# Expert-tile phase rewritten from runtime loops to a full unroll on all engines, with new slot numbering, prologue and wait placement

A Trainium2 kernel in raw Bass, reviewed for correctness before it was run.

## The reference

~~~python
import numpy as np
import jax
import jax.numpy as jnp
def _softmax(x, axis=-1):
    return jax.nn.softmax(x, axis=axis)
def _gelu(x):
    return jax.nn.gelu(x, approximate=True)
def _silu(x):
    return jax.nn.silu(x)
def _sigmoid(x):
    return jax.nn.sigmoid(x)
def _layernorm(x, axis=-1, eps=1e-05):
    m = jnp.mean(x, axis=axis, keepdims=True)
    v = jnp.var(x, axis=axis, keepdims=True)
    return (x - m) / jnp.sqrt(v + eps)
def _scatter_add(tgt, idx, src, axis=0):
    return tgt.at[idx].add(src)
def _segment_sum(src, seg, n):
    return jax.ops.segment_sum(src, seg, n)
kernel_name = 'mk_metaformer_d1_conv_nchw512_r4_29a44b'
def setup_inputs(seed: int=0):
    np.random.seed(seed)
    _w = jnp.asarray
    def _rec_inputs():
        import jax
        import jax.numpy as jnp
        _gk = jax.random.key(seed)
        x = -0.0003482 + 1 * jax.random.normal(jax.random.fold_in(_gk, 1), (4, 128, 24, 24), jnp.float32)
        return x
    x = _rec_inputs()
    def _L0_conv_setup():
        import jax, jax.numpy as jnp
        import numpy as np
        HEADS = 8
        DIM = 128
        SCALE = (DIM // HEADS) ** (-0.5)
        key = jax.random.key(seed)
        k1, k2, k3, k4 = jax.random.split(key, 4)
        B, C, H, W = (4, DIM, 24, 24)
        x = jax.random.normal(k1, (B, C, H, W), dtype=jnp.float32)
        w_qkv = jax.random.normal(k2, (3 * DIM, DIM), dtype=jnp.float32) * DIM ** (-0.5)
        w_out = jax.random.normal(k3, (DIM, DIM), dtype=jnp.float32) * DIM ** (-0.5)
        b_out = jax.random.normal(k4, (DIM,), dtype=jnp.float32) * 0.01
        return {'x': x, 'w_qkv': w_qkv, 'w_out': w_out, 'b_out': b_out}
    _L0_conv_all = _L0_conv_setup()
    _L0_conv_in = {k: v for k, v in _L0_conv_all.items() if k in ('w_qkv', 'w_out', 'b_out')}
    del _L0_conv_all
    def _L0_ffn_setup():
        import jax, jax.numpy as jnp
        import numpy as np
        K = 2
        key = jax.random.key(seed)
        k1, k2, k3, k4 = jax.random.split(key, 4)
        B, L, D, H, E = (8, 256, 128, 256, 16)
        x = jax.random.normal(k1, (B, L, D), dtype=jnp.float32)
        W_gate = jax.random.normal(k2, (D, E), dtype=jnp.float32) * 0.02
        W1 = jax.random.normal(k3, (E, D, H), dtype=jnp.float32) * 0.02
        W2 = jax.random.normal(k4, (E, H, D), dtype=jnp.float32) * 0.02
        return {'x': x, 'W_gate': W_gate, 'W1': W1, 'W2': W2}
    _L0_ffn_all = _L0_ffn_setup()
    _L0_ffn_in = {k: v for k, v in _L0_ffn_all.items() if k in ('W_gate', 'W1', 'W2')}
    del _L0_ffn_all
    return {'x': x, 'L0_conv_w_qkv': _L0_conv_in['w_qkv'], 'L0_conv_w_out': _L0_conv_in['w_out'], 'L0_conv_b_out': _L0_conv_in['b_out'], 'L0_ffn_W_gate': _L0_ffn_in['W_gate'], 'L0_ffn_W1': _L0_ffn_in['W1'], 'L0_ffn_W2': _L0_ffn_in['W2']}
def reference(x, L0_conv_w_qkv, L0_conv_w_out, L0_conv_b_out, L0_ffn_W_gate, L0_ffn_W1, L0_ffn_W2):
    import jax
    import jax.numpy as jnp
    def _L0_conv_ref(x, w_qkv, w_out, b_out):
        import jax, jax.numpy as jnp
        import numpy as np
        HEADS = 8
        DIM = 128
        SCALE = (DIM // HEADS) ** (-0.5)
        b, c, h, w = x.shape
        heads = HEADS
        d = c // heads
        qkv = jnp.einsum('bchw,oc->bohw', x, w_qkv)
        qkv = qkv.reshape(b, 3, heads, d, h, w)
        qkv = jnp.transpose(qkv, (1, 0, 2, 4, 5, 3))
        q, k, v = (qkv[0], qkv[1], qkv[2])
        dots = jnp.einsum('bhxid,bhxjd->bhxij', q, k) * SCALE
        attn = jax.nn.softmax(dots, axis=-1)
        out = jnp.einsum('bhxij,bhxjd->bhxid', attn, v)
        out = jnp.transpose(out, (0, 1, 4, 2, 3)).reshape(b, heads * d, h, w)
        out = jnp.einsum('bchw,oc->bohw', out, w_out) + b_out[None, :, None, None]
        return out
    def _L0_ffn_ref(x, W_gate, W1, W2):
        import jax, jax.numpy as jnp
        import numpy as np
        K = 2
        B, L, D = x.shape
        E = W_gate.shape[1]
        xf = x.reshape(-1, D)
        T = xf.shape[0]
        probs = jax.nn.softmax(xf @ W_gate, axis=-1)
        top_g, top_i = jax.lax.top_k(probs, K)
        gates = jnp.zeros((T, E), dtype=x.dtype).at[jnp.arange(T)[:, None], top_i].set(top_g)
        def step(y, params):
            W1e, W2e, ge = params
            h = jax.nn.gelu(xf @ W1e, approximate=False)
            return (y + ge[:, None] * (h @ W2e), None)
        y0 = jnp.zeros((T, D), dtype=x.dtype)
        y, _ = jax.lax.scan(step, y0, (W1, W2, gates.T))
        return y.reshape(B, L, D)
    def _gn(v, G=32, eps=1e-05):
        B_, C_, H_, W_ = v.shape
        g = v.reshape(B_, G, C_ // G, H_, W_)
        m = jnp.mean(g, axis=(2, 3, 4), keepdims=True)
        s = jnp.var(g, axis=(2, 3, 4), keepdims=True)
        return ((g - m) / jnp.sqrt(s + eps)).reshape(v.shape)
    def _ln_c(v, eps=1e-06):
        m = jnp.mean(v, axis=1, keepdims=True)
        s = jnp.var(v, axis=1, keepdims=True)
        return (v - m) / jnp.sqrt(s + eps)
    def _ln_t(v, eps=1e-05):
        m = jnp.mean(v, axis=-1, keepdims=True)
        s = jnp.var(v, axis=-1, keepdims=True)
        return (v - m) / jnp.sqrt(s + eps)
    def _to_tokens(v):
        B_, C_, H_, W_ = v.shape
        return v.reshape(B_, C_, H_ * W_).transpose(0, 2, 1)
    def _from_tokens(t, like):
        B_, C_, H_, W_ = like.shape
        return t.transpose(0, 2, 1).reshape(B_, C_, H_, W_)
    x = x + _L0_conv_ref(_ln_c(x), L0_conv_w_qkv, L0_conv_w_out, L0_conv_b_out)
    t = _to_tokens(x)
    t = t + _L0_ffn_ref(_ln_t(t), L0_ffn_W_gate, L0_ffn_W1, L0_ffn_W2)
    x = _from_tokens(t, x)
    return x
_drawn_inputs = setup_inputs
def setup_inputs(seed=0):
    import zlib
    import numpy as np
    out = dict(_drawn_inputs(seed))
    spreads = {}
    factors = {'L0_conv_b_out': 5.786, 'L0_ffn_W_gate': 8.0, 'L0_ffn_W1': 8.0, 'L0_ffn_W2': 8.0}
    for name, (base, spread) in spreads.items():
        noise = np.random.default_rng([zlib.crc32(name.encode()), seed]).standard_normal(out[name].shape)
        drawn = base * np.exp(spread * noise) if base else spread * noise
        out[name] = jnp.asarray(drawn.astype(out[name].dtype))
    for name, factor in factors.items():
        out[name] = (out[name] * factor).astype(out[name].dtype)
    return out
~~~

## The kernel before

This version passed the check below.

Parts that the change does not touch are left out, as marked.

~~~python
from contextlib import ExitStack
import numpy as np
import concourse.bass as bass
from concourse import mybir
F32 = mybir.dt.float32
BF16 = mybir.dt.bfloat16
I32 = mybir.dt.int32
U32 = mybir.dt.uint32
ALU = mybir.AluOpType
ACT = mybir.ActivationFunctionType
AX = mybir.AxisListType
P = 128
B, C, H, W = 4, 128, 24, 24
HEADS = 8
HD = C // HEADS
SCALE = HD ** -0.5
E = 16
HID = 256
NHALF = HID // P
EPS_C = 1e-6
EPS_T = 1e-5
TOK = B * H * W
TOPK = 2
RG = 4
WP = 32
GT = RG * W
HF = 2
HQ = HEADS // HF
NP = HEADS // 2
GROUPS = [4, 4, 4, 4, 4, 4]
NCH = len(GROUPS)
FIRST = [sum(GROUPS[:k]) for k in range(NCH)]
NGX = max(GROUPS)
CTX = NGX * GT
NBLK = TOK // P
DONE = [0] + [(FIRST[k] + GROUPS[k]) * GT // P for k in range(NCH)]
NBX = max(DONE[k + 1] - DONE[k] for k in range(NCH))
TS = 128
CAP = 2560
IDC, E0C, G0C, DGC, NMC, RSC = (C + i for i in range(6))
RW = C + 6
RA = E + RW
NT = (TOPK * TOK + E * (TS - 1)) // TS
XB = 16
WB = 4
NB = 4
HEAD = NT % XB
LOOPS = NT // XB - 1
E2 = 2 * E
YROWS = TOPK * TOK
WARM = 6
IN_RANGE = "clamped where the tile table is worked out"
SKIP = 8192
WCOLS = HID + NHALF * C
TLC = E + C
def build(nc, x, w_qkvT, w_out, w_outT, b_out, w_gate, w12, out):
    x_v = x.rearrange("b c h w -> c b (h w)")
    out_v = out.rearrange("b c h w -> c b (h w)")
    slots = nc.dram_tensor("slots", (E * CAP, RW), F32, kind="Internal").ap()
    y_rows = nc.dram_tensor("y_rows", (YROWS, C), F32, kind="Internal").ap()
    ctx = ExitStack()
    with ctx:
        def sb(name, shape, dt=F32):
            return ctx.enter_context(nc.sbuf_tensor(name, shape, dt))
        def sem(name):
            return ctx.enter_context(nc.semaphore(name))
# ... lines 67 to 72 left out
        wg = sb("wg", [P, E])
        w_sb = sb("w_sb", [P, E, WCOLS])
        id_rows = sb("id_rows", [P, TLC])
        wgc, ident = id_rows[:, 0:E], id_rows[:, E:]
        pj_rows = sb("pj_rows", [P, TLC])
        cmat = sb("cmat", [P, P])
# ... lines 79 to 101 left out
        NSX = HF * NGX * HQ
# ... lines 103 to 161 left out
        FB = 4
        YB = [(m, min(m + FB, NBLK)) for m in range(0, NBLK, FB)]
# ... lines 164 to 167 left out
        ps = ctx.enter_context(nc.psum_tensor("ps", [P, 8 * 512], F32))
        def bank(i, n=512, p=P):
            return ps[0:p, i * 512:i * 512 + n]
        XC_Q, VAR_K, S0, POS_B, AV0, V_B, TR_B = 0, 1, 2, 3, 4, 4, 6
        CNT = ps[0:P, 5 * 512:5 * 512 + E2]
        TAB = ps[0:P, 5 * 512 + 128:5 * 512 + 128 + 3 * NT]
# ... lines 174 to 235 left out
        s_tab = sem("s_tab")
        s_ld = [sem(f"s_ld{i}") for i in range(XB)]
        s_xq = sem("s_xq")
        s_trx = sem("s_trx")
        s_xT = sem("s_xT")
        s_h = sem("s_h")
        s_g = sem("s_g")
        s_is1 = sem("s_is1")
        s_off1 = sem("s_off1")
        s_ret = sem("s_ret")
        s_we = sem("s_we")
        s_yp = sem("s_yp")
        s_y = sem("s_y")
        s_ysc = [sem(f"s_ysc{i}") for i in range(XB)]
        s_yk = [sem(f"s_yk{i}") for i in range(len(YB))]
        s_ys0 = sem("s_ys0")
        s_ys = sem("s_ys")
        s_yt = sem("s_yt")
        s_fin = sem("s_fin")
        s_out = sem("s_out")
        s_rs, s_mx, s_den, s_rden, s_nrm, s_bst, s_bmv, s_rs2, s_m8, s_i8, s_dm, s_rg, s_lnv, s_lnv2, s_mt, s_df = [
            sem(f"s_{k}") for k in (
                "rs", "mx", "den", "rden", "nrm", "bst", "bmv", "rs2", "m8", "i8", "dm", "rg", "lnv", "lnv2", "mt", "df")]
        NCST = 13
        def has(k):
            return 0 <= k < NCH
        XCUT = [0, 576, 1152, TOK]
        def xpiece(k):
            return next(i for i in range(3) if cols(k).stop <= XCUT[i + 1])
        def tiles(eng, step, last=NT):
            for j in range(HEAD):
                step(0, j)
            with eng.Fori(0, LOOPS) as i:
                for j in range(HEAD, HEAD + XB):
                    step(i, j)
            for t in range(HEAD + LOOPS * XB, last):
                step(0, t)
        def at(j):
            return (j - HEAD) % XB
        def used(i, j):
            return i * 16 + 16 * ((j - HEAD) // XB + 1 + (at(j) >= XB - HEAD))
        block = ctx.enter_context(nc.Block())
        @block.sync
        def _(sp):
            sp.dma_start(x_sb[:, 0:576], x_v[:, 0, :]).then_inc(s_xin[0], 16)
            sp.dma_start(wT[:, :, :], w_qkvT.rearrange("c (a o) -> c a o", a=3)).then_inc(s_wqkv, 16)
            sp.dma_start(x_sb[:, 576:1152], x_v[:, 1, :]).then_inc(s_xin[1], 16)
            sp.dma_start(x_sb[:, 1152:].rearrange("c (b n) -> c b n", b=2), x_v[:, 2:, :]).then_inc(s_xin[2], 16)
            sp.wait_ge(s_cstv, 2)
            sp.wait_ge(s_xin[2], 16)
            sp.dma_start(slots.rearrange("(e p) w -> p e w", e=E)[0:TS, :, :],
                         pad_rows[:, :].unsqueeze(1).broadcast_to([P, E, RW])).then_inc(s_pre, 16)
            sp.dma_start(w_sb[:, :, :], w12.rearrange("e d n -> d e n")).then_inc(s_wl, 16)
            early = -(-(TOPK * DONE[NCH - 1] * P - E * (TS - 1)) // TS)
            sp.wait_ge(s_tab, 1)
            sp.wait_ge(s_scat[0], 16 * TOPK * DONE[NCH - 1])
            def load(off, i, j):
                sp.dma_start(xs[at(j)], slots[bass.DynSlice(off, TS), :]).then_inc(s_ld[at(j)], 16)
            def offsets(t, n):
                return nc.values_load_multi_w_load_instructions(
                    rowoff[0:1, bass.ds(t, n)], engines=(sp.engine,), min_val=0, max_val=E * CAP - TS,
                    skip_runtime_bounds_check_because=IN_RANGE)[1]
            assert early < XB
            for j0 in range(0, XB, 4):
                for j, off in enumerate(offsets(j0, 4)):
                    if j0 + j == early:
                        sp.wait_ge(s_scat[1], 16 * TOPK * (NBLK - DONE[NCH - 1]))
                    load(off, 0, j0 + j)
            def reload(i, j, off):
                sp.wait_ge(s_xq, i * XB + j + 1)
                sp.wait_ge(s_ret, i * XB + j + 1)
                load(off, i, j)
            for j, off in enumerate(offsets(XB, HEAD)):
                reload(0, j, off)
            with sp.Fori(0, LOOPS) as i:
                for j0 in range(0, XB, XB // 2):
                    for j, off in enumerate(offsets(i * XB + HEAD + XB + j0, XB // 2)):
                        reload(i, HEAD + j0 + j, off)
            for t in range(NT - XB, NT):
                sp.wait_ge(s_ysc[at(t)], used(0, t))
            y_v = y_rows.rearrange("(n p k) d -> p n (k d)", k=TOPK, p=P)
            for b, (n0, n1) in enumerate(YB):
                sp.dma_start(yk[:, n0:n1, :], y_v[:, n0:n1, :]).then_inc(s_yk[b], 16)
            for b in range(B):
                sp.wait_ge(s_fin, -(-(b + 1) * (TOK // B) // (FB * P)))
                sp.dma_start(out_v[:, b, :], fin[:, b * (TOK // B):(b + 1) * (TOK // B)]).then_inc(s_out, 16)
            sp.wait_ge(s_out, 16 * B)
        @block.gpsimd
        def _(pool):
            g = nc.gpsimd
            g.memset(ident, 0.0).then_inc(s_cst, 1)
            g.memset(tri[:, :], 0.0).then_inc(s_cst, 1)
            g.memset(hmask[:, :], 1.0).then_inc(s_cst, 1)
            pool.wait_ge(s_cst, 3)
            g.affine_select(out=ident, in_=ident, compare_op=ALU.not_equal, fill=1.0,
                            base=0, pattern=[[-1, P]], channel_multiplier=1).then_inc(s_cst, 1)
            g.affine_select(out=tri[:, :], in_=tri[:, :], compare_op=ALU.is_ge, fill=1.0,
                            base=0, pattern=[[-1, P]], channel_multiplier=1).then_inc(s_cst, 1)
            g.affine_select(out=hmask[:, :], in_=hmask[:, :], compare_op=ALU.is_ge, fill=0.0,
                            base=0, pattern=[[-HD, HEADS]], channel_multiplier=1).then_inc(s_cst, 1)
            pool.wait_ge(s_cst, 6)
            g.affine_select(out=hmask[:, :], in_=hmask[:, :], compare_op=ALU.is_ge, fill=0.0,
                            base=HD - 1, pattern=[[HD, HEADS]], channel_multiplier=-1).then_inc(s_cst, 1)
            exact = dict(allow_small_or_imprecise_dtypes=True)
            g.iota(iota_e[:, :], pattern=[[1, E]], base=0, channel_multiplier=0).then_inc(s_cst, 1)
            g.iota(ebase[:, :], pattern=[[CAP, E]], base=0, channel_multiplier=0, **exact).then_inc(s_cst, 1)
            g.iota(iota_s[:, :], pattern=[[0, 1]], base=0, channel_multiplier=TS, **exact).then_inc(s_cst, 1)
            g.iota(iota_p[:, :], pattern=[[0, 1]], base=0, channel_multiplier=1, **exact).then_inc(s_cst, 1)
            g.iota(trow[:, :, E + IDC], pattern=[[TOPK * P, NBLK]], base=0, channel_multiplier=TOPK, **exact)
# ... lines 345 to 347 left out
            def with_bias(k):
                pool.wait_ge(s_xin[xpiece(k)], 16)
                g.tensor_scalar(xb_sb[:, cols(k)], x_sb[:, cols(k)], bo[:, 0:1], None, ALU.add).then_inc(s_xb, 1)
            def add_counts(k):
                pool.wait_ge(s_oh, k + 1)
                n = nblk(k)
                if k > 0:
                    pool.wait_ge(s_macc, k)
                g.tensor_tensor(mt[:, 0:n, :], oh[:, DONE[k]:DONE[k + 1], 0, :], oh[:, DONE[k]:DONE[k + 1], 1, :],
                                ALU.add).then_inc(s_mt, 1)
                pool.wait_ge(s_mt, k + 1)
                pool.wait_ge(s_pos, k + 1)
                g.tensor_tensor(macc[:, 0:n, :], macc[:, 0:n, :], mt[:, 0:n, :], ALU.add).then_inc(s_macc, 1)
            def scatter_rows(k):
                pool.wait_ge(s_meta, k + 1)
                pool.sem_inc(s_carrier, 1)
                for b in blocks(k):
                    if b == DONE[k] + 1 and k + 2 < NCH:
                        pool.wait_ge(s_av, k + 3)
                    for j in range(TOPK):
                        g.indirect_dma_start(
                            out=slots[:, :], out_offset=bass.IndirectOffsetOnAxis(ap=dest[:, b, j:j + 1], axis=0),
                            in_=trow[:, b, E:RA], in_offset=None).then_inc(s_scat[k // (NCH - 1)], 16)
            pool.wait_ge(s_bo, 16)
            for k in range(NCH):
                with_bias(k)
            pool.wait_ge(s_pre, 16)
            for k in range(NCH):
                if k + 1 < NCH:
                    add_counts(k)
                scatter_rows(k)
            def scatter_outputs(i, j):
                b = at(j)
                pool.wait_ge(s_y, i * XB + j + 1)
                pool.sem_inc(s_carrier, 1)
                g.indirect_dma_start(
                    out=y_rows[:, :], out_offset=bass.IndirectOffsetOnAxis(ap=ret[:, b:b + 1], axis=0),
                    in_=y_sb[b][:, :], in_offset=None,
                    bounds_check=YROWS - 1, oob_is_err=False).then_inc(s_ysc[b], 16)
            tiles(pool, scatter_outputs)
        @block.scalar
        def _(act):
            a = nc.scalar
            act.dma_start(wg[:, :], w_gate).then_inc(s_wg, 16)
            act.dma_start(wout_sb[:, :], w_out).then_inc(s_wout, 16)
            act.dma_start(pj_rows[:, E:], w_outT).then_inc(s_wout, 16)
            act.dma_start(bo[:, :], b_out.rearrange("(c a) -> c a", a=1)).then_inc(s_bo, 16)
            act.preload_act_table_set("natural_log_exp_and_others")
            def gate_weights():
                act.wait_ge(s_wtp, 1)
                a.activation(wgc, bank(S0, E), ACT.Copy).then_inc(s_wgc, 1)
                act.wait_ge(s_wtp, 2)
                a.activation(pj_rows[:, 0:E], bank(S0 + 1, E), ACT.Copy).then_inc(s_wt, 1)
            def squares(k, c):
                act.wait_ge(s_xc, k + 1)
                a.activation(sq[c][:, 0:ct(k)], bank(XC_Q, ct(k)), ACT.Square).then_inc(s_sq, 1)
            def channel_rstd(k):
                act.wait_ge(s_var, k + 1)
                if k > 0:
                    act.wait_ge(s_xn, k)
                a.activation(lnv[:, 0:ct(k)], bank(VAR_K, ct(k)), ACT.Ln, bias=eps_c[:, 0:1]).then_inc(s_lnv, 1)
                act.wait_ge(s_lnv, k + 1)
                a.activation(rstd[:, 0:ct(k)], lnv[:, 0:ct(k)], ACT.Exp, scale=-0.5).then_inc(s_rs, 1)
            def queries(k, c):
                n = GROUPS[k] * RG
                act.wait_ge(s_qp, k + 1)
                a.activation(qs[c][:, 0:n * WP].rearrange("p (a w) -> p a w", w=WP)[:, :, 0:W],
                             bank(XC_Q, ct(k)).rearrange("p (a w) -> p a w", w=W), ACT.Copy).then_inc(s_q, 1)
            def masked_keys(k, c):
                act.wait_ge(s_kp, k + 1)
                for hq in range(HQ):
                    last = a.activation(km[c][:, hq, 0:ct(k)], bank(VAR_K, ct(k)), ACT.Identity,
                                        bias=zero_c[:, 0:1], scale=kmask[:, hq:hq + 1])
                last.then_inc(s_km, 1)
            def values(k, c):
                n = GROUPS[k] * C
                act.wait_ge(s_vp, k + 1)
                a.activation(vs[c][:, 0:n], bank(V_B, n), ACT.Copy).then_inc(s_vs, 1)
            def exps(k, c):
                n = HF * GROUPS[k] * HQ
                act.wait_ge(s_sub, k + 1)
                a.activation(ex[c][:, 0:n, 0:W], es[c][:, 0:n * W].rearrange("p (a j) -> p a j", j=W),
                             ACT.Exp).then_inc(s_e, 1)
            def first_heads(k):
                act.wait_ge(s_av, k + 1)
                a.activation(av0[:, 0:ct(k)].rearrange("p (r n) -> p r n", r=RG), av_view(k)[:, :, 0, :], ACT.Identity,
                             bias=zero_c[:, 0:1], scale=pmask[:, 0:1]).then_inc(s_av0, 1)
            def token_rows(k):
                n = nblk(k)
                act.wait_ge(s_lg, k + 1)
                a.activation(trow[:, DONE[k]:DONE[k + 1], 0:TLC],
                             bank(TR_B, n * TLC).rearrange("p (b e) -> p b e", b=n), ACT.Copy).then_inc(s_tl, 1)
            def token_rstd(k):
                n = nblk(k)
                act.wait_ge(s_bmv, k + 1)
                a.activation(lnv2[:, 0:n], bmv[:, 0:n, 1], ACT.Ln, bias=eps_t[:, 0:1]).then_inc(s_lnv2, 1)
                act.wait_ge(s_lnv2, k + 1)
                a.activation(trow[:, DONE[k]:DONE[k + 1], E + RSC], lnv2[:, 0:n], ACT.Exp,
                             scale=-0.5).then_inc(s_rs2, 1)
            def gate_exps(k):
                act.wait_ge(s_m0, k + 1)
                for i, b in enumerate(blocks(k)):
                    a.activation(junk[:, i, :], trow[:, b, 0:E], ACT.Exp, bias=nb0[:, i:i + 1],
                                 scale=trow[:, b, E + RSC:E + RSC + 1], accum_out=esum[:, i:i + 1])
                a.activation(e2[:, 0:nblk(k)], dmr[:, 0:nblk(k)], ACT.Exp).then_inc(s_gx, 1)
            def step(n):
                c, o = n % 2, (n + 1) % 2
                if has(n):
# ... lines 456 to 468 left out
                if has(n - 3):
                    gate_exps(n - 3)
                if has(n):
                    queries(n, c)
                    masked_keys(n, c)
                if has(n - 2):
                    token_rows(n - 2)
            act.wait_ge(s_cst, NCST)
            act.wait_ge(s_cstv, 2)
            for n in range(NCH + 3):
                step(n)
            act.preload_act_table_set("gelu_and_others")
            def normed(i, j):
                rows = xs[at(j)]
                act.wait_ge(s_ld[at(j)], used(i, j))
                a.activation(xq[j % 2][:, :], rows[:, 0:C], ACT.Identity, bias=rows[:, NMC:NMC + 1],
                             scale=rows[:, RSC:RSC + 1]).then_inc(s_xq, 1)
            def take_xT(i, j):
                act.wait_ge(s_trx, i * XB + j + 1)
                a.activation(xT[j % 2][:, :], bank(j % 2, TS), ACT.Copy).then_inc(s_xT, 1)
            def gelu(i, j):
                act.wait_ge(s_h, i * XB + j + 1)
                a.activation(hT[j % 2][:, :, :].rearrange("p f s -> p (f s)"), bank(2 + j % 2, HID),
                             ACT.Gelu).then_inc(s_g, 1)
            def tile(i, j):
                last = isinstance(i, int)
                if not last or j + 2 < NT:
                    take_xT(i, j + 2)
                if not last or j + 3 < NT:
                    normed(i, j + 3)
                if not last or j + 1 < NT:
                    gelu(i, j + 1)
            normed(0, 0)
            normed(0, 1)
            take_xT(0, 0)
            normed(0, 2)
            take_xT(0, 1)
            gelu(0, 0)
            tiles(act, tile)
        @block.vector
        def _(dve):
            v = nc.vector
            v.memset(zero_c[:, :], 0.0)
            v.memset(eps_c[:, :], EPS_C)
            v.memset(eps_t[:, :], EPS_T)
            v.memset(zeros[:, :], 0.0)
            v.memset(pad_rows[:, :], 0.0).then_inc(s_cstv, 1)
            dve.wait_ge(s_cstv, 1)
            v.memset(pad_rows[:, IDC:IDC + 1], float(SKIP))
            v.memset(avg[:, :], 1.0 / C)
            dve.wait_ge(s_cst, 7)
            for f in range(HF):
                v.tensor_scalar(hscale[:, f, :], hmask[:, f * HQ:(f + 1) * HQ], SCALE, None,
                                ALU.mult).then_inc(s_masks, 1)
            v.tensor_reduce(pmask[:, :], hmask[:, :].rearrange("c (p a) -> c a p", a=2), AX.X,
                            ALU.add).then_inc(s_masks, 1)
            dve.wait_ge(s_masks, 3)
            v.tensor_tensor(kmask[:, :], hscale[:, 0, :], hscale[:, 1, :], ALU.add)
            v.tensor_scalar(cmat[:, :], ident, -1.0 / C, None, ALU.add).then_inc(s_cstv, 1)
            v.memset(ones[:, :], 1.0)
            v.memset(one_e[:, :], 1.0)
# ... lines 530 to 536 left out
            def layer_norm(k, c):
                dve.wait_ge(s_rs, k + 1)
                v.tensor_tensor(xn[c][:, 0:GROUPS[k] * P].rearrange("p (g a j) -> p a g j", a=RG, j=WP)[:, :, :, 0:W],
                                bank(XC_Q, ct(k)).rearrange("p (a g j) -> p a g j", a=RG, j=W),
                                rstd[:, 0:ct(k)].rearrange("p (a g j) -> p a g j", a=RG, j=W),
                                ALU.mult).then_inc(s_xn, 1)
# ... lines 543 to 555 left out
            def row_sum(k, c):
                n = HF * GROUPS[k] * HQ
                dve.wait_ge(s_e, k + 1)
                v.tensor_reduce(den[:, 0:n], ex[c][:, 0:n, 0:W], AX.X, ALU.add).then_inc(s_den, 1)
            def row_scale(k):
                n = HF * GROUPS[k] * HQ
# ... lines 562 to 573 left out
            def attn_out(k):
                dve.wait_ge(s_av0, k + 1)
                v.scalar_tensor_tensor(o_all[:, cols(k)].rearrange("p (r n) -> p r n", r=RG), av_view(k)[:, :, 1, :],
                                       pmask[:, 1:2], av0[:, 0:ct(k)].rearrange("p (r n) -> p r n", r=RG),
                                       ALU.mult, ALU.add).then_inc(s_o, 1)
            def token_stats(k):
                dve.wait_ge(s_tl, k + 1)
# ... lines 581 to 616 left out
            def places(k):
# ... lines 618 to 622 left out
                dve.wait_ge(s_pr, k + 1)
                v.tensor_reduce(destf[:, 0:n, :], prod[:, 0:n, :, :], AX.X, ALU.add).then_inc(s_df, 1)
            def gates(k):
                n = nblk(k)
# ... lines 627 to 640 left out
            def tile_list():
# ... lines 642 to 664 left out
                case, first, count, row, expert = (sums5[:, k:k + 1] for k in range(5))
                then(v.scalar_tensor_tensor(list_row[:, :], first, -float(TS), iota_s[:, :], ALU.mult, ALU.add),
                     v.tensor_scalar(none[:, :], case, float(E2), float(TS), ALU.is_equal, ALU.mult))
                then(v.tensor_tensor(list_row[:, :], list_row[:, :], row, ALU.add))
                then(v.scalar_tensor_tensor(start[:, :], count, -float(TS), list_row[:, :], ALU.add, ALU.min))
                then(v.tensor_scalar(start[:, :], start[:, :], 0.0, None, ALU.max))
                v.scalar_tensor_tensor(vals[:, 0:1], expert, float(CAP), start[:, :], ALU.mult, ALU.add)
                v.tensor_copy(vals[:, 1:2], expert)
                v.tensor_scalar(vals[:, 2:3], list_row[:, :], start[:, 0:1], none[:, 0:1], ALU.subtract,
                                ALU.add).then_inc(s_facts, 1)
            def step(n):
                c, o = n % 2, (n + 1) % 2
                if has(n - 2):
# ... lines 678 to 706 left out
            for n in range(NCH + 3):
                step(n)
            dve.wait_ge(s_tabp, 1)
            v.tensor_copy(rowoff, TAB[:, 0:NT]).then_inc(s_tab, 1)
            v.tensor_scalar(woff, TAB[:, NT:2 * NT], float(WCOLS), None, ALU.mult).then_inc(s_tab, 1)
            v.tensor_copy(ecol[:, :], TAB[:, NT:2 * NT]).then_inc(s_tab, 1)
            v.tensor_scalar(skip[:, :], TAB[:, 2 * NT:], iota_p[:, 0:1], float(SKIP), ALU.is_gt,
                            ALU.mult).then_inc(s_tab, 1)
            dve.wait_ge(s_tab, 4)
            w_flat = w_sb[:, :, :].rearrange("p e n -> p (e n)")
            def expert_offsets(t, n):
                return nc.values_load_multi_w_load_instructions(
                    woff[0:1, bass.ds(t, n)], engines=(dve.engine,), min_val=0, max_val=(E - 1) * WCOLS,
                    skip_runtime_bounds_check_because=IN_RANGE)[1]
            def weights(j, off):
                v.tensor_copy(we[j % WB][:, :], w_flat[:, bass.ds(off, WCOLS)]).then_inc(s_we, 1)
            def destinations(i, j, n):
                b, t = at(j), i * XB + j
                for q in range(n):
                    dve.wait_ge(s_ld[b + q], used(i, j + q))
                    if j + q >= XB or not isinstance(i, int):
                        dve.wait_ge(s_ysc[b + q], used(i, j + q) - 16)
                rows = xs_all[:, b:b + n, :]
                v.tensor_tensor(is1[:, 0:n], rows[:, :, E0C], ecol[:, bass.ds(t, n)], ALU.not_equal).then_inc(s_is1, n)
                dve.wait_ge(s_is1, t + n)
                v.tensor_tensor(more[:, 0:n], is1[:, 0:n], rows[:, :, DGC], ALU.mult)
                v.tensor_tensor(off1[:, 0:n], is1[:, 0:n], skip[:, bass.ds(t, n)], ALU.add).then_inc(s_off1, n)
                dve.wait_ge(s_off1, t + n)
                v.tensor_tensor(gate[:, b:b + n], more[:, 0:n], rows[:, :, G0C], ALU.add)
                v.tensor_tensor(ret[:, b:b + n], off1[:, 0:n], rows[:, :, IDC], ALU.add).then_inc(s_ret, n)
            def gated(i, j):
                dve.wait_ge(s_yp, i * XB + j + 1)
                v.tensor_scalar(y_sb[at(j)][:, :], bank(6 + j % 2, C), gate[:, at(j):at(j) + 1], None,
                                ALU.mult).then_inc(s_y, 1)
            offs = []
            def tile(i, j):
                last = isinstance(i, int)
                t = i * XB + j
                gated(i, j)
                if (j - HEAD) % NB == 0:
                    offs[:] = [None] * 3 + list(expert_offsets(t + 3, min(NB, NT - j - 3) if last else NB)) \
                        if not last or j + 3 < NT else []
                q = 3 + (j - HEAD) % NB
                if not last or j + 3 < NT:
                    weights(j + 3, offs[q])
                if (j - HEAD) % NB == 0 and (not last or j + NB < NT):
                    destinations(i, j + NB, NB)
            dve.wait_ge(s_wl, 16)
            first = expert_offsets(0, 2 * HEAD)
            for j in range(HEAD):
                weights(j, first[j])
            offs[:] = [None] * 4 + list(first[HEAD:])
            destinations(0, 0, HEAD)
            destinations(0, HEAD, NB)
            tiles(dve, tile)
            def both(b, n0, n1):
                dve.wait_ge(s_yk[b], 16)
                v.tensor_tensor(ysum[:, n0:n1, :], yk[:, n0:n1, 0:C], yk[:, n0:n1, C:],
                                ALU.add).then_inc(s_ys0, 1)
                dve.wait_ge(s_ys0, b + 1)
                v.tensor_tensor(ysum[:, n0:n1, :], ysum[:, n0:n1, :], trow[:, n0:n1, E:E + C],
                                ALU.add).then_inc(s_ys, 1)
            def last_copy(b, n0, n1):
                dve.wait_ge(s_yt, b + 1)
                v.tensor_copy(fin[:, n0 * P:n1 * P], ps[:, n0 * P:n1 * P]).then_inc(s_fin, 1)
            both(0, *YB[0])
            for b in range(len(YB)):
                if b + 1 < len(YB):
                    both(b + 1, *YB[b + 1])
                last_copy(b, *YB[b])
        @block.tensor
        def _(pe):
            mm = nc.tensor.matmul
            pe.wait_ge(s_cstv, 1)
            for _ in range(WARM):
                mm(bank(7), zeros[:, 0:P], zeros[:, :], start=True, stop=True)
            pe.wait_ge(s_cst, NCST)
            pe.wait_ge(s_cstv, 2)
            def gate_weights():
                pe.wait_ge(s_wg, 16)
                mm(bank(S0, E), cmat[:, :], wg[:, :], start=True, stop=True).then_inc(s_wtp, 1)
                pe.wait_ge(s_wout, 32)
                pe.wait_ge(s_wgc, 1)
                mm(bank(S0 + 1, E), wout_sb[:, :], wgc, start=True, stop=True).then_inc(s_wtp, 1)
                pe.wait_ge(s_wt, 1)
            def centre(k):
                pe.wait_ge(s_xin[xpiece(k)], 16)
                if k > 0:
                    pe.wait_ge(s_q, k)
                mm(bank(XC_Q, ct(k)), cmat[:, :], x_sb[:, cols(k)], start=True, stop=True).then_inc(s_xc, 1)
            def variance(k, c):
                pe.wait_ge(s_sq, k + 1)
                if k > 0:
                    pe.wait_ge(s_km, k)
                mm(bank(VAR_K, ct(k)), avg[:, :], sq[c][:, 0:ct(k)], start=True, stop=True).then_inc(s_var, 1)
            def xn_cols(k, c):
                return xn[c][:, 0:GROUPS[k] * RG * WP].rearrange("p (a w) -> p a w", w=WP)[:, :, 0:W]
            def query_proj(k, c):
                pe.wait_ge(s_wqkv, 16)
                pe.wait_ge(s_xn, k + 1)
                mm(bank(XC_Q, ct(k)), wT[:, 0, :], xn_cols(k, c), start=True, stop=True).then_inc(s_qp, 1)
            def key_proj(k, c):
                mm(bank(VAR_K, ct(k)), wT[:, 1, :], xn_cols(k, c), start=True, stop=True).then_inc(s_kp, 1)
            def value_rows(k, c):
                if k == 1:
# ... lines 812 to 836 left out
            def attend(k, c):
                ng = GROUPS[k]
                view = av_view(k)
                pe.wait_ge(s_vs, min(k + 2, NCH))
                if k > 0:
                    pe.wait_ge(s_tl, k)
# ... lines 843 to 861 left out
            def places(k):
                n = nblk(k)
                pos = pos_view(k)
                pe.wait_ge(s_oh, k + 1)
                pe.wait_ge(s_sub, min(k + 3, NCH))
                if k > 0:
                    pe.wait_ge(s_macc, k)
                pe.sem_inc(s_carrier, 1)
                mm(pos, ones[0:1, :], ebase_b[0:1, :].unsqueeze(1).broadcast_to([1, n, E]), start=True, stop=False)
                if k > 0:
                    for i in range(NBX):
                        mm(pos, ones[:, :], macc[:, i, :].unsqueeze(1).broadcast_to([P, n, E]), start=False, stop=False)
                for i, b in enumerate(blocks(k)):
                    if i + 1 < n:
                        for j in range(TOPK):
                            mm(pos[:, (i + 1) * E:], ones[:, :],
                               oh[:, b, j, :].unsqueeze(1).broadcast_to([P, n - i - 1, E]), start=False, stop=False)
                for j in range(TOPK):
                    last = mm(pos, tri[:, :], oh[:, DONE[k]:DONE[k + 1], j, :], start=False, stop=(j == TOPK - 1))
                last.then_inc(s_pos, 1)
            def counts():
# ... lines 883 to 886 left out
                for i in range(NBX):
                    mm(CNT[:, 0:E], ones[:, :], macc[:, i, :], start=(i == 0), stop=(i == NBX - 1))
                for i in range(NBX):
                    mm(CNT[:, E:], ones[:, :], macc[:, i, :], start=(i == 0), stop=False)
                for b in blocks(k):
                    for j in range(TOPK):
                        last = mm(CNT[:, E:], ones[:, :], oh[:, b, j, :], start=False,
                                  stop=(b == NBLK - 1 and j == TOPK - 1))
                last.then_inc(s_cnt, 1)
            def step(n):
                c, o = n % 2, (n + 1) % 2
                if has(n):
# ... lines 899 to 913 left out
                    centre(n + 1)
                if has(n):
                    value_rows(n, c)
                    scores(n, c)
            centre(0)
            for n in range(NCH + 3):
                step(n)
            pe.wait_ge(s_facts, 1)
            for k in range(3):
                last = mm(TAB[:, k * NT:(k + 1) * NT], vals[0:NT, k:k + 1].broadcast_to([NT, P]),
                          ident[0:NT, 0:NT], start=True, stop=True)
            last.then_inc(s_tabp, 1)
            def rows_T(i, j):
                pe.wait_ge(s_xq, i * XB + j + 1)
                nc.tensor.transpose(bank(j % 2, TS), xq[j % 2][:, :], ident).then_inc(s_trx, 1)
            def hidden(i, j):
                pe.wait_ge(s_we, i * XB + j + 1)
                pe.wait_ge(s_xT, i * XB + j + 1)
                for f in range(NHALF):
                    last = mm(ps[:, (2 + j % 2) * 512 + f * TS:(2 + j % 2) * 512 + (f + 1) * TS],
                              we[j % WB][:, f * P:(f + 1) * P], xT[j % 2][:, :], start=True, stop=True)
                last.then_inc(s_h, 1)
            def outputs(i, j):
                if isinstance(i, int) and j == NT - 1:
                    pe.wait_ge(s_y, NT - 2)
                pe.wait_ge(s_g, i * XB + j + 1)
                for f in range(NHALF):
                    last = mm(bank(6 + j % 2, C), hT[j % 2][:, f, :],
                              we[j % WB][:, HID + f * C:HID + (f + 1) * C], start=(f == 0), stop=(f == NHALF - 1))
                last.then_inc(s_yp, 1)
            def tile(i, j):
                last = isinstance(i, int)
                if not last or j + 2 < NT:
                    rows_T(i, j + 2)
                if not last or j + 1 < NT:
                    hidden(i, j + 1)
                outputs(i, j)
            rows_T(0, 0)
            rows_T(0, 1)
            hidden(0, 0)
            tiles(pe, tile)
            pe.wait_ge(s_y, NT)
            for b, (n0, n1) in enumerate(YB):
                pe.wait_ge(s_ys, b + 1)
                for m in range(n0, n1):
                    last = nc.tensor.transpose(ps[:, m * P:(m + 1) * P], ysum[:, m, :], ident)
                last.then_inc(s_yt, 1)
_INS = ["x", "w_qkvT", "w_out", "w_outT", "b_out", "w_gate", "w12"]
def kernel(**inputs):
    import concourse.bacc as bacc
    from concourse.bass_utils import run_bass_kernel_spmd
    w1, w2 = inputs["L0_ffn_W1"], inputs["L0_ffn_W2"]
    halves = np.asarray(w2).reshape(E, NHALF, P, C).transpose(0, 2, 1, 3).reshape(E, P, NHALF * C)
    laid = {
        "x": inputs["x"],
# ... lines 969 to 977 left out
    for name in _INS:
        a = np.ascontiguousarray(laid[name])
        arrays[f"in_{name}"] = a
        args.append(nc.dram_tensor(f"in_{name}", a.shape, mybir.dt.from_np(a.dtype), kind="ExternalInput").ap())
    out = nc.dram_tensor("out_x", (B, C, H, W), F32, kind="ExternalOutput").ap()
    build(nc, *args, out)
    r = run_bass_kernel_spmd(nc, [arrays], core_ids=[0])
    return r.results[0]["out_x"]
~~~

## The change

The 51 expert tiles were run as a head, a runtime `Fori` loop and a tail. The change unrolls them fully on every engine, so slot indices, semaphore targets and table slices become build-time constants (`at(t) = t % XB`, `used(t) = 16 * (t // XB + 1)`). Register loads and destination work go in aligned groups of `NB`, and only the first group is worked out before the tile loop. The wait for an expert's copied weights moves from TensorE's `hidden` to ScalarE's `take_xT`, so TensorE waits only on `s_xT` there.

~~~diff
--- before.py
+++ after.py
@@ -43,10 +43,8 @@
 NT = (TOPK * TOK + E * (TS - 1)) // TS
 XB = 16
 WB = 4
 NB = 4
-HEAD = NT % XB
-LOOPS = NT // XB - 1
 E2 = 2 * E
 YROWS = TOPK * TOK
 WARM = 6
 IN_RANGE = "clamped where the tile table is worked out"
@@ -261,20 +259,12 @@
             return 0 <= k < NCH
         XCUT = [0, 576, 1152, TOK]
         def xpiece(k):
             return next(i for i in range(3) if cols(k).stop <= XCUT[i + 1])
-        def tiles(eng, step, last=NT):
-            for j in range(HEAD):
-                step(0, j)
-            with eng.Fori(0, LOOPS) as i:
-                for j in range(HEAD, HEAD + XB):
-                    step(i, j)
-            for t in range(HEAD + LOOPS * XB, last):
-                step(0, t)
-        def at(j):
-            return (j - HEAD) % XB
-        def used(i, j):
-            return i * 16 + 16 * ((j - HEAD) // XB + 1 + (at(j) >= XB - HEAD))
+        def at(t):
+            return t % XB
+        def used(t):
+            return 16 * (t // XB + 1)
         block = ctx.enter_context(nc.Block())
         @block.sync
         def _(sp):
             sp.dma_start(x_sb[:, 0:576], x_v[:, 0, :]).then_inc(s_xin[0], 16)
@@ -288,32 +278,26 @@
             sp.dma_start(w_sb[:, :, :], w12.rearrange("e d n -> d e n")).then_inc(s_wl, 16)
             early = -(-(TOPK * DONE[NCH - 1] * P - E * (TS - 1)) // TS)
             sp.wait_ge(s_tab, 1)
             sp.wait_ge(s_scat[0], 16 * TOPK * DONE[NCH - 1])
-            def load(off, i, j):
-                sp.dma_start(xs[at(j)], slots[bass.DynSlice(off, TS), :]).then_inc(s_ld[at(j)], 16)
+            def load(off, t):
+                sp.dma_start(xs[at(t)], slots[bass.DynSlice(off, TS), :]).then_inc(s_ld[at(t)], 16)
             def offsets(t, n):
                 return nc.values_load_multi_w_load_instructions(
-                    rowoff[0:1, bass.ds(t, n)], engines=(sp.engine,), min_val=0, max_val=E * CAP - TS,
+                    rowoff[0:1, t:t + n], engines=(sp.engine,), min_val=0, max_val=E * CAP - TS,
                     skip_runtime_bounds_check_because=IN_RANGE)[1]
             assert early < XB
-            for j0 in range(0, XB, 4):
-                for j, off in enumerate(offsets(j0, 4)):
-                    if j0 + j == early:
+            for t0 in range(0, NT, NB):
+                n = min(NB, NT - t0)
+                for t, off in zip(range(t0, t0 + n), offsets(t0, n)):
+                    if t == early:
                         sp.wait_ge(s_scat[1], 16 * TOPK * (NBLK - DONE[NCH - 1]))
-                    load(off, 0, j0 + j)
-            def reload(i, j, off):
-                sp.wait_ge(s_xq, i * XB + j + 1)
-                sp.wait_ge(s_ret, i * XB + j + 1)
-                load(off, i, j)
-            for j, off in enumerate(offsets(XB, HEAD)):
-                reload(0, j, off)
-            with sp.Fori(0, LOOPS) as i:
-                for j0 in range(0, XB, XB // 2):
-                    for j, off in enumerate(offsets(i * XB + HEAD + XB + j0, XB // 2)):
-                        reload(i, HEAD + j0 + j, off)
+                    if t >= XB:
+                        sp.wait_ge(s_xq, t - XB + 1)
+                        sp.wait_ge(s_ret, t - XB + 1)
+                    load(off, t)
             for t in range(NT - XB, NT):
-                sp.wait_ge(s_ysc[at(t)], used(0, t))
+                sp.wait_ge(s_ysc[at(t)], used(t))
             y_v = y_rows.rearrange("(n p k) d -> p n (k d)", k=TOPK, p=P)
             for b, (n0, n1) in enumerate(YB):
                 sp.dma_start(yk[:, n0:n1, :], y_v[:, n0:n1, :]).then_inc(s_yk[b], 16)
             for b in range(B):
@@ -375,17 +359,18 @@
             for k in range(NCH):
                 if k + 1 < NCH:
                     add_counts(k)
                 scatter_rows(k)
-            def scatter_outputs(i, j):
-                b = at(j)
-                pool.wait_ge(s_y, i * XB + j + 1)
+            def scatter_outputs(t):
+                b = at(t)
+                pool.wait_ge(s_y, t + 1)
                 pool.sem_inc(s_carrier, 1)
                 g.indirect_dma_start(
                     out=y_rows[:, :], out_offset=bass.IndirectOffsetOnAxis(ap=ret[:, b:b + 1], axis=0),
                     in_=y_sb[b][:, :], in_offset=None,
                     bounds_check=YROWS - 1, oob_is_err=False).then_inc(s_ysc[b], 16)
-            tiles(pool, scatter_outputs)
+            for t in range(NT):
+                scatter_outputs(t)
         @block.scalar
         def _(act):
             a = nc.scalar
             act.dma_start(wg[:, :], w_gate).then_inc(s_wg, 16)
@@ -477,35 +462,34 @@
             act.wait_ge(s_cstv, 2)
             for n in range(NCH + 3):
                 step(n)
             act.preload_act_table_set("gelu_and_others")
-            def normed(i, j):
-                rows = xs[at(j)]
-                act.wait_ge(s_ld[at(j)], used(i, j))
-                a.activation(xq[j % 2][:, :], rows[:, 0:C], ACT.Identity, bias=rows[:, NMC:NMC + 1],
+            def normed(t):
+                rows = xs[at(t)]
+                act.wait_ge(s_ld[at(t)], used(t))
+                a.activation(xq[t % 2][:, :], rows[:, 0:C], ACT.Identity, bias=rows[:, NMC:NMC + 1],
                              scale=rows[:, RSC:RSC + 1]).then_inc(s_xq, 1)
-            def take_xT(i, j):
-                act.wait_ge(s_trx, i * XB + j + 1)
-                a.activation(xT[j % 2][:, :], bank(j % 2, TS), ACT.Copy).then_inc(s_xT, 1)
-            def gelu(i, j):
-                act.wait_ge(s_h, i * XB + j + 1)
-                a.activation(hT[j % 2][:, :, :].rearrange("p f s -> p (f s)"), bank(2 + j % 2, HID),
+            def take_xT(t):
+                act.wait_ge(s_we, t + 1)
+                act.wait_ge(s_trx, t + 1)
+                a.activation(xT[t % 2][:, :], bank(t % 2, TS), ACT.Copy).then_inc(s_xT, 1)
+            def gelu(t):
+                act.wait_ge(s_h, t + 1)
+                a.activation(hT[t % 2][:, :, :].rearrange("p f s -> p (f s)"), bank(2 + t % 2, HID),
                              ACT.Gelu).then_inc(s_g, 1)
-            def tile(i, j):
-                last = isinstance(i, int)
-                if not last or j + 2 < NT:
-                    take_xT(i, j + 2)
-                if not last or j + 3 < NT:
-                    normed(i, j + 3)
-                if not last or j + 1 < NT:
-                    gelu(i, j + 1)
-            normed(0, 0)
-            normed(0, 1)
-            take_xT(0, 0)
-            normed(0, 2)
-            take_xT(0, 1)
-            gelu(0, 0)
-            tiles(act, tile)
+            normed(0)
+            normed(1)
+            take_xT(0)
+            normed(2)
+            take_xT(1)
+            gelu(0)
+            for t in range(NT):
+                if t + 2 < NT:
+                    take_xT(t + 2)
+                if t + 3 < NT:
+                    normed(t + 3)
+                if t + 1 < NT:
+                    gelu(t + 1)
         @block.vector
         def _(dve):
             v = nc.vector
             v.memset(zero_c[:, :], 0.0)
@@ -715,51 +699,43 @@
             dve.wait_ge(s_tab, 4)
             w_flat = w_sb[:, :, :].rearrange("p e n -> p (e n)")
             def expert_offsets(t, n):
                 return nc.values_load_multi_w_load_instructions(
-                    woff[0:1, bass.ds(t, n)], engines=(dve.engine,), min_val=0, max_val=(E - 1) * WCOLS,
+                    woff[0:1, t:t + n], engines=(dve.engine,), min_val=0, max_val=(E - 1) * WCOLS,
                     skip_runtime_bounds_check_because=IN_RANGE)[1]
-            def weights(j, off):
-                v.tensor_copy(we[j % WB][:, :], w_flat[:, bass.ds(off, WCOLS)]).then_inc(s_we, 1)
-            def destinations(i, j, n):
-                b, t = at(j), i * XB + j
+            def weights(t, off):
+                v.tensor_copy(we[t % WB][:, :], w_flat[:, bass.ds(off, WCOLS)]).then_inc(s_we, 1)
+            def destinations(t, n):
+                b = at(t)
                 for q in range(n):
-                    dve.wait_ge(s_ld[b + q], used(i, j + q))
-                    if j + q >= XB or not isinstance(i, int):
-                        dve.wait_ge(s_ysc[b + q], used(i, j + q) - 16)
+                    dve.wait_ge(s_ld[b + q], used(t + q))
+                    if t + q >= XB:
+                        dve.wait_ge(s_ysc[b + q], used(t + q) - 16)
                 rows = xs_all[:, b:b + n, :]
-                v.tensor_tensor(is1[:, 0:n], rows[:, :, E0C], ecol[:, bass.ds(t, n)], ALU.not_equal).then_inc(s_is1, n)
+                v.tensor_tensor(is1[:, 0:n], rows[:, :, E0C], ecol[:, t:t + n], ALU.not_equal).then_inc(s_is1, n)
                 dve.wait_ge(s_is1, t + n)
                 v.tensor_tensor(more[:, 0:n], is1[:, 0:n], rows[:, :, DGC], ALU.mult)
-                v.tensor_tensor(off1[:, 0:n], is1[:, 0:n], skip[:, bass.ds(t, n)], ALU.add).then_inc(s_off1, n)
+                v.tensor_tensor(off1[:, 0:n], is1[:, 0:n], skip[:, t:t + n], ALU.add).then_inc(s_off1, n)
                 dve.wait_ge(s_off1, t + n)
                 v.tensor_tensor(gate[:, b:b + n], more[:, 0:n], rows[:, :, G0C], ALU.add)
                 v.tensor_tensor(ret[:, b:b + n], off1[:, 0:n], rows[:, :, IDC], ALU.add).then_inc(s_ret, n)
-            def gated(i, j):
-                dve.wait_ge(s_yp, i * XB + j + 1)
-                v.tensor_scalar(y_sb[at(j)][:, :], bank(6 + j % 2, C), gate[:, at(j):at(j) + 1], None,
+            def gated(t):
+                dve.wait_ge(s_yp, t + 1)
+                v.tensor_scalar(y_sb[at(t)][:, :], bank(6 + t % 2, C), gate[:, at(t):at(t) + 1], None,
                                 ALU.mult).then_inc(s_y, 1)
-            offs = []
-            def tile(i, j):
-                last = isinstance(i, int)
-                t = i * XB + j
-                gated(i, j)
-                if (j - HEAD) % NB == 0:
-                    offs[:] = [None] * 3 + list(expert_offsets(t + 3, min(NB, NT - j - 3) if last else NB)) \
-                        if not last or j + 3 < NT else []
-                q = 3 + (j - HEAD) % NB
-                if not last or j + 3 < NT:
-                    weights(j + 3, offs[q])
-                if (j - HEAD) % NB == 0 and (not last or j + NB < NT):
-                    destinations(i, j + NB, NB)
             dve.wait_ge(s_wl, 16)
-            first = expert_offsets(0, 2 * HEAD)
-            for j in range(HEAD):
-                weights(j, first[j])
-            offs[:] = [None] * 4 + list(first[HEAD:])
-            destinations(0, 0, HEAD)
-            destinations(0, HEAD, NB)
-            tiles(dve, tile)
+            offs = expert_offsets(0, NB)
+            for t in range(3):
+                weights(t, offs[t])
+            destinations(0, NB)
+            for t in range(NT):
+                gated(t)
+                if t + 3 < NT:
+                    if (t + 3) % NB == 0:
+                        offs = expert_offsets(t + 3, min(NB, NT - t - 3))
+                    weights(t + 3, offs[(t + 3) % NB])
+                if t % NB == 0 and t + NB < NT:
+                    destinations(t + NB, min(NB, NT - t - NB))
             def both(b, n0, n1):
                 dve.wait_ge(s_yk[b], 16)
                 v.tensor_tensor(ysum[:, n0:n1, :], yk[:, n0:n1, 0:C], yk[:, n0:n1, C:],
                                 ALU.add).then_inc(s_ys0, 1)
@@ -922,37 +898,34 @@
             for k in range(3):
                 last = mm(TAB[:, k * NT:(k + 1) * NT], vals[0:NT, k:k + 1].broadcast_to([NT, P]),
                           ident[0:NT, 0:NT], start=True, stop=True)
             last.then_inc(s_tabp, 1)
-            def rows_T(i, j):
-                pe.wait_ge(s_xq, i * XB + j + 1)
-                nc.tensor.transpose(bank(j % 2, TS), xq[j % 2][:, :], ident).then_inc(s_trx, 1)
-            def hidden(i, j):
-                pe.wait_ge(s_we, i * XB + j + 1)
-                pe.wait_ge(s_xT, i * XB + j + 1)
+            def rows_T(t):
+                pe.wait_ge(s_xq, t + 1)
+                nc.tensor.transpose(bank(t % 2, TS), xq[t % 2][:, :], ident).then_inc(s_trx, 1)
+            def hidden(t):
+                pe.wait_ge(s_xT, t + 1)
                 for f in range(NHALF):
-                    last = mm(ps[:, (2 + j % 2) * 512 + f * TS:(2 + j % 2) * 512 + (f + 1) * TS],
-                              we[j % WB][:, f * P:(f + 1) * P], xT[j % 2][:, :], start=True, stop=True)
+                    last = mm(ps[:, (2 + t % 2) * 512 + f * TS:(2 + t % 2) * 512 + (f + 1) * TS],
+                              we[t % WB][:, f * P:(f + 1) * P], xT[t % 2][:, :], start=True, stop=True)
                 last.then_inc(s_h, 1)
-            def outputs(i, j):
-                if isinstance(i, int) and j == NT - 1:
+            def outputs(t):
+                if t == NT - 1:
                     pe.wait_ge(s_y, NT - 2)
-                pe.wait_ge(s_g, i * XB + j + 1)
+                pe.wait_ge(s_g, t + 1)
                 for f in range(NHALF):
-                    last = mm(bank(6 + j % 2, C), hT[j % 2][:, f, :],
-                              we[j % WB][:, HID + f * C:HID + (f + 1) * C], start=(f == 0), stop=(f == NHALF - 1))
+                    last = mm(bank(6 + t % 2, C), hT[t % 2][:, f, :],
+                              we[t % WB][:, HID + f * C:HID + (f + 1) * C], start=(f == 0), stop=(f == NHALF - 1))
                 last.then_inc(s_yp, 1)
-            def tile(i, j):
-                last = isinstance(i, int)
-                if not last or j + 2 < NT:
-                    rows_T(i, j + 2)
-                if not last or j + 1 < NT:
-                    hidden(i, j + 1)
-                outputs(i, j)
-            rows_T(0, 0)
-            rows_T(0, 1)
-            hidden(0, 0)
-            tiles(pe, tile)
+            rows_T(0)
+            rows_T(1)
+            hidden(0)
+            for t in range(NT):
+                if t + 2 < NT:
+                    rows_T(t + 2)
+                if t + 1 < NT:
+                    hidden(t + 1)
+                outputs(t)
             pe.wait_ge(s_y, NT)
             for b, (n0, n1) in enumerate(YB):
                 pe.wait_ge(s_ys, b + 1)
                 for m in range(n0, n1):
~~~

## The check

The check is the build for the chip, then a run in the instruction-level simulator with its race detector on. The run must end, and the outputs must be finite and agree with the reference within bounds. The ways it can end:

A. it passes
B. a data race: two accesses to the same memory (SBUF, PSUM or DRAM) that nothing orders, a PSUM bank conflict among them
C. a semaphore race: a wait that different increments can meet, or an increment or clear that is not ordered with a wait and can change what the wait sees
D. deadlock or hang: instructions wait on each other for ever, whether the build finds the cycle, the simulator stops, or the run times out
E. NaN or inf turns up in an output or on the way
F. wrong values: finite, but they differ from the reference by more than the check allows
G. a read of memory that was never written or still holds another tile's data, or an access out of bounds
H. the build refuses the kernel: no space, an operand or instruction that the hardware rules do not allow, or a check of the builder such as low-precision accumulation
I. the chip stops the program with an error

## The review, before the run

**Counts.** TOK = 2304, so NT = (4608 + 2032)//128 = 51. The load groups are twelve of 4 and one of 3. `early` = ceil(1808/128) = 15, inside the group 12..15, so the `s_scat[1]` wait is still reached.

**Slots and totals.** Destination groups start at multiples of 4, so `b + n` never passes 16. `s_ret`, `s_is1` and `s_off1` grow 4, 8, …, 48, 51, which matches `t + n`. The final SP waits cover t = 35..50: slots 3..15 reach 48 and slots 0..2 reach 64, as `used` says.

**xs reuse.** The load of tile t waits for `s_xq` and `s_ret` at t-15, so both readers of tile t-16 are done. Safe.

**ret and y_sb reuse.** `destinations` waits for `s_ysc` at `used - 16` before either is rewritten. Safe.

**we.** `weights(t+3)` follows `gated(t)`, so `outputs(t-1)`, the last reader of that slot, is done. The read side is now s_we → ACT wait → `take_xT` → s_xT → `hidden`, which is transitive and sound.

**PSUM.**
- Banks 0/1: `rows_T(t)` waits on `normed(t)`, issued after `take_xT(t-2)`.
- Banks 2/3: `hidden(t)` waits on `take_xT(t)`, issued after `gelu(t-2)`.
- Banks 6/7: `outputs(t)` follows `hidden(t+1)`, hence s_we ≥ t+2, hence `gated(t-2)`. The last tile keeps its explicit `s_y` wait of NT-2.

**xq, xT, hT.** Each rewrite follows a PE increment issued after the old read. Safe.

**Deadlock.** `take_xT(t+2)` needs `weights(t+2)`, issued after `gated(t-1)`. That needs `gelu(t-1)`, issued by ACT in trip t-2. There is no cycle. The prologue needs only weights 0..2, which precede every VectorE wait on later work.

**Registers.** `offs[(t + 3) % NB]` matches its group: `offs[3]` serves tile 3, a new group is loaded at t+3 = 4, and the last group has three entries. Few values are live at once.

**Least trusted place: `gate` at the start of the VectorE loop.** `destinations` ends with the write of `gate[:, b:b + n]`, which has no increment, and then the write of `ret`, which increments `s_ret`. VectorE never waits on `s_ret`. `gated(t)` then reads `gate[:, at(t):at(t) + 1]` as a scalar operand after waiting only for `s_yp`.

The old prologue called `destinations(0, 0, HEAD)` and then `destinations(0, HEAD, NB)`. The second call's wait on `s_is1` proved the first call's `gate` write finished before tile 0 read it. Later groups were covered because a `weights` copy issued after the write fed s_we, PE and s_yp.

The new order is weights 0, 1, 2, then `destinations(0, NB)`, then `gated(0)`. `s_yp ≥ 1` implies `gelu(0)` and `hidden(1)`, hence at most s_we ≥ 2. Those copies precede the `gate` write, and nothing on PE or ACT depends on `s_ret`. So `gated(0)` reads `gate[:, 0:1]` with no semaphore after its write.

`gated(1)` is safe because `destinations(4, 4)` waits on `s_is1` first. Later tiles are covered by that or by s_we. Only tile 0 is exposed.

The Trainium skill's page on VectorE perf modes says DRAIN does not make a same-engine read after write safe. It also says one intervening op removed the stale read in measurement, and here the `ret` op intervenes. In time the write very likely lands first, so the values would be right. A detector working by ordering should still object. The code's own `s_off1` wait guards reads of `more` and `off1` that also have one op between, which suggests such distance does not count.

**Numerics.** Unchanged.

Chances: A 35%, B 55%, C 2%, D 2%, E 1%, F 1%, G 1%, H 3%, I 0%.

Forecast: B

## The result

The version failed with a data race.

~~~text
RaceCondition: Single-core race (core 0)
READ(gate) without proper synchronization with prior op WRITE(gate) which is DVE instruction #249, but this READ is only synchronized with DVE instructions through #248.
Prior Instruction I-1952 : DVE TensorTensor wait:S[s_off1]>=4 out=[dt.float32@gate_set:[[16, 128], [1, 4]]] in=[dt.float32@more_set:[[4, 128], [1, 4]], dt.float32@xs_all_set+130:[[2144, 128], [134, 4]]] op=AluOpType.add 
Current Instruction I-1955 : DVE TensorScalarPtr wait:S[s_yp]>=1 out=[dt.float32@y_sb0_set:[[128, 128], [1, 128]]] in=[dt.float32@ps_set+3072:[[4096, 128], [1, 128]], dt.float32@gate_set:[[16, 128], [1, 1]]] op0=AluOpType.mult reverse0=False op1=AluOpType.bypass reverse1=False apply_transpose=False is_tensor_scalar_addr=False is_scalar_tensor_tensor=False is_tensor_tensor_scan=False negate_second_output=False  update:S[s_y]++1
~~~

## The repair

A later version passed the same check. Against the failing version:

~~~diff
--- before.py
+++ after.py
@@ -721,18 +721,19 @@
             def gated(t):
                 dve.wait_ge(s_yp, t + 1)
                 v.tensor_scalar(y_sb[at(t)][:, :], bank(6 + t % 2, C), gate[:, at(t):at(t) + 1], None,
                                 ALU.mult).then_inc(s_y, 1)
             dve.wait_ge(s_wl, 16)
             offs = expert_offsets(0, NB)
             for t in range(3):
                 weights(t, offs[t])
             destinations(0, NB)
+            dve.wait_ge(s_ret, NB)
             for t in range(NT):
                 gated(t)
                 if t + 3 < NT:
                     if (t + 3) % NB == 0:
                         offs = expert_offsets(t + 3, min(NB, NT - t - 3))
                     weights(t + 3, offs[(t + 3) % NB])
                 if t % NB == 0 and t + NB < NT:
                     destinations(t + NB, min(NB, NT - t - NB))
             def both(b, n0, n1):
~~~

## Why

**The fault.** The new VectorE prologue runs `weights` for tiles 0, 1 and 2, then `destinations(0, NB)`, then goes straight to `gated(0)`. In `destinations`, the write `v.tensor_tensor(gate[:, b:b + n], more[:, 0:n], rows[:, :, G0C], ALU.add)` carries no increment. The following write of `ret` does `.then_inc(s_ret, n)`, but VectorE never waits on `s_ret`. `gated(0)` reads `gate[:, at(t):at(t) + 1]` as its scalar operand after only `dve.wait_ge(s_yp, t + 1)`.

**The tool's message.** The prior instruction waits for `S[s_off1]>=4` and reads `xs_all_set+130`. With `G0C = C + 2 = 130` and n = 4, it is the `gate` write of `destinations(0, NB)`. The current instruction waits for `S[s_yp]>=1` and writes `y_sb0_set`, so it is `gated(0)`. The read is credited through #248, while the write is #249. The instruction issued just before the `gate` write is the `off1` write, and `dve.wait_ge(s_off1, t + n)` waits for it. The credit therefore fits that wait, one instruction short.

**Why `s_yp` adds nothing.** `s_yp >= 1` means `outputs(0)` finished. On TensorE that comes after `hidden(1)`, which needs `take_xT(1)` and so `s_we >= 2`. It also needs `gelu(0)`. The `weights` copies of tiles 0 to 2 are all issued before the `gate` write, so no path through TensorE or ScalarE returns to VectorE with proof of that write.

**Why the old code passed.** With HEAD = 3 it called `destinations(0, 0, HEAD)` and then `destinations(0, HEAD, NB)`. The second call's `s_is1` wait, for 3 + 4 = 7, can be met only by an instruction issued after the first call's `gate` write. That ordered tile 0's read, although the wait was written for `is1`. The new prologue makes one call, for tiles 0 to 3, and the next call comes after `gated(0)`, so that wait no longer stands before the read.

**Why only tile 0.** In trip 0, `destinations(4, 4)` waits for `s_is1 >= 8`, which orders the first group's `gate` write before `gated(1)`. For a later group starting at g, the write is in trip g-4. `gated(g)` needs `s_yp >= g+1`, which needs `s_we >= g+2`, met by the copy of tile g+1 in trip g-2 (for the last group, 44 and 46). That copy is issued after the write.

**The repair.** The one added line, `dve.wait_ge(s_ret, NB)`, is the whole difference. The `ret` write follows the `gate` write on the same engine and raises `s_ret` by 4. Only VectorE raises `s_ret`, so at that point the value 4 can come from nothing else. The wait names an instruction issued after the `gate` write, and the checker credits an engine's instructions as a prefix ("through #248"). This is a real order on the accesses, of the same kind as the code's other same-engine waits, so it does more than silence the check.

**What has nothing to do with it.** The repair leaves the slot formulas, the load groups, the unrolled loops and the move of the `s_we` wait from `hidden` to `take_xT` untouched, and the version passed. With the wait still in `hidden`, `s_yp >= 1` would also imply only `s_we >= 2`, so keeping it there would not have helped (not run).

**Not settled.** The evidence does not show whether the values would have been wrong, because the check stopped at the race.

## On a chip

Probably harmless in practice, though nothing guarantees it. The Trainium skill's page on VectorE perf modes measures stale reads when a `[P,1]` result feeds the very next VectorE instruction with no semaphore, and says one intervening op removed them; here the `ret` write intervenes. This exact sequence was not run on a chip.

## The review in hindsight

The review forecast B and named the buffer, the write, the read and the tile that the tool reported. The deciding step was following what `s_yp >= 1` implies back to VectorE: "hence at most s_we ≥ 2. Those copies precede the `gate` write, and nothing on PE or ACT depends on `s_ret`." It did not accept same-engine program order as an ordering.

The second useful step was asking why the old version had been safe. It found that the second prologue call's `s_is1` wait had covered the first call's `gate` write, and that the new order has no such wait before `gated(0)`. It also bounded the fault correctly to tile 0 by noting that `destinations(4, 4)` waits before `gated(1)`; a repair of one wait before the loop then passed.

Its remark that a detector working by ordering would object even with one op between is what the tool did. Its clearing of the slot reuse, counts, banks and moved `s_we` wait also held, since the repaired version left them as they were and passed. One statement is too wide: from tile 16 on, ScalarE's `normed` does depend on `s_ret`, through the reloads that raise `s_ld`; for tile 0 this changes nothing.

## What to carry to other kernels

When a prologue is merged or reordered, list every write without an increment and find the wait that orders each of its readers, on the same engine too. A wait written for one buffer may be the only thing ordering another, and it vanishes with the call that held it. For a wait that returns through other engines, work out the latest instruction of the first engine that it proves finished. On VectorE, neither program order nor the pipeline DRAIN that follows each op counts as that proof.
